# A change to a kernel

A Trainium2 kernel in Tile for eight cores. Each change is traced through the code before it is run; then its result is given, and at the end why.

## The inputs

From the reference program:

~~~python
kernel_name = 'mk_decoder_postln_d1_seqx_r4_e05b19'
~~~

The reference program's inputs, by name, type and shape, before any split over the cores:

~~~text
x: bfloat16 [16, 256, 256]
ctx_1024: bfloat16 [16, 256, 256]
L0_attn_w_attn: bfloat16 [256, 288]
L0_attn_w_proj: bfloat16 [256, 256]
L0_xattn_Wq: bfloat16 [256, 256]
L0_xattn_Wkv: bfloat16 [256, 512]
L0_xattn_Wproj: bfloat16 [256, 256]
L0_xattn_q_gamma: bfloat16 [16]
L0_xattn_k_gamma: bfloat16 [16]
L0_ffn_weights: bfloat16 [256, 256]
L0_ffn_scale: bfloat16 [256]
L0_ffn_bias: bfloat16 [256]
~~~

## The kernel

This version passes the check below.

~~~python
import concourse.bass as bass
from concourse import mybir
from concourse.libnrt import (
    PhysicalAddress,
    get_dma_mask_from_physical,
    logical_to_physical_core_id,
)
F32 = mybir.dt.float32
BF = mybir.dt.bfloat16
AF = mybir.ActivationFunctionType
OP = mybir.AluOpType
AX = mybir.AxisListType
P = 128
D = 256
H = 16
HD = 16
NB = 2
def input_shard_spec():
    return {
        "x": (("core_a", "core_b", "hbm"), None, None),
        "ctx_1024": (("core_a", "core_b", "hbm"), None, None),
    }
def kernel(tc, ins, outs):
    nc = tc.nc
    out = outs[0]
    nc.scalar.preload_act_table_set("natural_log_exp_and_others")
    with tc.sbuf_pool(name="const", bufs=1) as cp, tc.sbuf_pool(
        name="work", bufs=4
    ) as wp, tc.sbuf_pool(name="pp", bufs=8) as pp, tc.psum_pool(
        name="ps", bufs=2
    ) as ps, tc.psum_pool(name="po", bufs=2) as po, tc.psum_pool(name="pm", bufs=2) as pm:
        every = cp.tile([P, 8, 4, D], BF, name="every")
        nc.vector.memset(every[:], 0.0)
        with tc.collective(
            replica_groups=[list(range(8))], shared_outs=[every[:]], sems=4
        ) as cc:
            body(tc, nc, ins, out, cc, every, cp, wp, pp, ps, po, pm)
def body(tc, nc, ins, out, cc, every, cp, wp, pp, ps, po, pm):
    x_sb = cp.tile([P, 4, D], BF, name="x_sb")
    xv = ins["x"].rearrange("b (t p) d -> p (b t) d", p=P)
    w_qkv = cp.tile([P, 2, 288], BF, name="w_qkv")
    c_sb = cp.tile([P, 4, D], BF, name="c_sb")
    cv = ins["ctx_1024"].rearrange("b (t p) d -> p (b t) d", p=P)
    w_p1 = cp.tile([P, 2, D], BF, name="w_p1")
    w_q2 = cp.tile([P, 2, D], BF, name="w_q2")
    w_kv2 = cp.tile([P, 2, 2 * D], BF, name="w_kv2")
    w_p2 = cp.tile([P, 2, D], BF, name="w_p2")
    w_f = cp.tile([P, 2, D], BF, name="w_f")
    g2 = cp.tile([1, 2, HD], BF, name="g2")
    f_sc = cp.tile([1, D], BF, name="f_sc")
    f_b = cp.tile([1, D], BF, name="f_b")
    def wload(eng, t, nm):
        eng.dma_start(out=t[:], in_=ins[nm].rearrange("(c p) n -> p c n", p=P))
    def row(eng, dst, nm):
        eng.dma_start(out=dst, in_=ins[nm].rearrange("(o d) -> o d", o=1))
    nc.sync.dma_start(out=x_sb[:, 0:2, :], in_=xv[:, 0:2, :])
    wload(nc.scalar, w_qkv, "L0_attn_w_attn")
    nc.sync.dma_start(out=x_sb[:, 2:4, :], in_=xv[:, 2:4, :])
    nc.scalar.dma_start(out=c_sb[:], in_=cv[:])
    wload(nc.sync, w_kv2, "L0_xattn_Wkv")
    row(nc.sync, g2[:, 0, :], "L0_xattn_q_gamma")
    row(nc.scalar, g2[:, 1, :], "L0_xattn_k_gamma")
    wload(nc.sync, w_p1, "L0_attn_w_proj")
    wload(nc.sync, w_q2, "L0_xattn_Wq")
    wload(nc.sync, w_f, "L0_ffn_weights")
    wload(nc.sync, w_p2, "L0_xattn_Wproj")
    row(nc.sync, f_sc[:], "L0_ffn_scale")
    row(nc.sync, f_b[:], "L0_ffn_bias")
    ident = cp.tile([P, P], BF, name="ident")
    nc.gpsimd.memset(ident[:], 1.0)
    nc.gpsimd.affine_select(
        out=ident[:], in_=ident[:], pattern=[[-1, P]], compare_op=OP.is_equal,
        fill=0.0, base=0, channel_multiplier=1,
    )
    blk8 = cp.tile([P, 8], F32, name="blk8")
    nc.gpsimd.memset(blk8[:], 1.0)
    nc.gpsimd.affine_select(
        out=blk8[:], in_=blk8[:], pattern=[[-16, 8]], compare_op=OP.is_ge,
        fill=0.0, base=0, channel_multiplier=1,
    )
    nc.gpsimd.affine_select(
        out=blk8[:], in_=blk8[:], pattern=[[16, 8]], compare_op=OP.is_ge,
        fill=0.0, base=15, channel_multiplier=-1,
    )
    meo = cp.tile([P, 2], F32, name="meo")
    b8 = blk8[:].rearrange("p (j e) -> p e j", e=2)
    nc.vector.tensor_reduce(out=meo[:], in_=b8, axis=AX.X, op=OP.add)
    blkc = cp.tile([P, 2, H], BF, name="blkc")
    nc.vector.memset(blkc[:], 0.0)
    for c in range(2):
        nc.vector.tensor_scalar(
            out=blkc[:, c, 8 * c : 8 * c + 8], in0=blk8[:], scalar1=1.0 / HD,
            scalar2=None, op0=OP.mult,
        )
    ones = cp.tile([1, P], BF, name="ones")
    nc.vector.memset(ones[:], 1.0)
    one32 = cp.tile([1, 1], F32, name="one32")
    nc.vector.memset(one32[:], 1.0)
    mhalf = cp.tile([P, 1], F32, name="mhalf")
    nc.vector.memset(mhalf[:], -0.5)
    eps6 = cp.tile([P, 1], F32, name="eps6")
    nc.vector.memset(eps6[:], 1e-6)
    wk_rep = cp.tile([P, 2, P], BF, name="wk_rep")
    for c in range(2):
        nc.vector.tensor_copy(
            out=wk_rep[:, c, :].rearrange("p (j d) -> p j d", d=HD),
            in_=w_qkv[:, c, 256:272].unsqueeze(1).to_broadcast([P, 8, HD]),
        )
    def mm_tile():
        return pm.tile([P, 512], F32, name="mm", tag="mm")
    def mm_tile_bf():
        return pm.tile([P, 1024], BF, name="mmb", tag="mm")
    def transposed(srcs, dst, evac):
        tp = mm_tile_bf()
        n = len(srcs)
        v = tp[:, 0 : 2 * n * P].rearrange("p (c n) -> p c n", c=2)
        for t, src in enumerate(srcs):
            for c in range(2):
                nc.tensor.transpose(
                    v[:, c, t * P : (t + 1) * P], src[:, c * P : (c + 1) * P], ident[:]
                )
        evac(out=dst, in_=v)
    def proj_T(w, c0, srcT, n):
        qp = mm_tile()
        qv = qp[:, 0 : 2 * n].rearrange("p (c n) -> p c n", c=2)
        for c in range(2):
            for k in range(2):
                nc.tensor.matmul(
                    qv[:, c, :], lhsT=w[:, k, c0 + c * P : c0 + (c + 1) * P],
                    rhs=srcT[:, k, :], start=(k == 0), stop=(k == 1),
                )
        return qv
    qT1, ke1, ko1, v1 = {}, {}, {}, {}
    def self_proj(b):
        xT = cp.tile([P, 2, 256], BF, name=f"xT{b}")
        transposed([x_sb[:, 2 * b + i, :] for i in range(2)], xT[:], nc.vector.tensor_copy)
        kp = mm_tile()
        for k in range(2):
            nc.tensor.matmul(
                kp[:, 0:256], lhsT=wk_rep[:, k, :], rhs=xT[:, k, :],
                start=(k == 0), stop=(k == 1),
            )
        ke = cp.tile([P, 256], BF, name=f"ke1{b}")
        ko = cp.tile([P, 256], BF, name=f"ko1{b}")
        nc.vector.tensor_scalar(out=ke[:], in0=kp[:, 0:256], scalar1=meo[:, 0:1], scalar2=None, op0=OP.mult)
        nc.vector.tensor_scalar(out=ko[:], in0=kp[:, 0:256], scalar1=meo[:, 1:2], scalar2=None, op0=OP.mult)
        qv = proj_T(w_qkv, 0, xT, 256)
        q = cp.tile([P, 2, 256], BF, name=f"qT1{b}")
        nc.scalar.copy(out=q[:], in_=qv)
        vp = mm_tile()
        for tt in range(2):
            for k in range(2):
                nc.tensor.matmul(
                    vp[:, tt * 16 : tt * 16 + 16], lhsT=xT[:, k, tt * P : (tt + 1) * P],
                    rhs=w_qkv[:, k, 272:288], start=(k == 0), stop=(k == 1),
                )
        v = cp.tile([P, 2, 17], BF, name=f"v1{b}")
        nc.gpsimd.memset(v[:], 1.0)
        nc.vector.tensor_copy(
            out=v[:, :, 0:16], in_=vp[:, 0:32].rearrange("p (t d) -> p t d", t=2)
        )
        qT1[b], ke1[b], ko1[b], v1[b] = q, ke, ko, v
    def rms_rstd(srcT, nt, tag):
        sq = wp.tile([P, 2, nt * P], BF, name="sq", tag="sq" + tag)
        nc.gpsimd.tensor_tensor(out=sq[:], in0=srcT, in1=srcT, op=OP.mult)
        sp = mm_tile()
        for tt in range(nt):
            for c in range(2):
                nc.tensor.matmul(
                    sp[:, tt * 16 : tt * 16 + 16], lhsT=sq[:, c, tt * P : (tt + 1) * P],
                    rhs=blkc[:, c, :], start=(c == 0), stop=(c == 1),
                )
        lnv = wp.tile([P, nt * H], F32, name="lnv", tag="lnv" + tag)
        nc.scalar.activation(out=lnv[:], in_=sp[:, 0 : nt * H], func=AF.Ln, bias=eps6[:])
        rs = wp.tile([P, nt * H], BF, name="rs", tag="rs" + tag)
        nc.scalar.activation(out=rs[:], in_=lnv[:], func=AF.Exp, scale=-0.5)
        rx = wp.tile([P, nt, 2, P], BF, name="rx", tag="rx" + tag)
        nc.gpsimd.tensor_copy(
            out=rx[:].rearrange("p t c (h d) -> p (t c h) d", d=HD),
            in_=rs[:].unsqueeze(2).to_broadcast([P, nt * H, HD]),
        )
        rp = mm_tile()
        rv = rp[:, 0 : 2 * nt * P].rearrange("p (c n) -> p c n", c=2)
        for tt in range(nt):
            for c in range(2):
                nc.tensor.matmul(
                    rv[:, c, tt * P : (tt + 1) * P], lhsT=rx[:, tt, c, :], rhs=ident[:],
                    start=True, stop=True,
                )
        return rv
    gmeo = cp.tile([P, 2], F32, name="gmeo")
    def gamma_prep():
        grow = cp.tile([1, 8, HD], F32, name="grow")
        gpr = cp.tile([1, HD], F32, name="gpr")
        nc.vector.tensor_tensor(out=gpr[:], in0=g2[:, 0, :], in1=g2[:, 1, :], op=OP.mult)
        nc.vector.tensor_copy(out=grow[:], in_=gpr[:].unsqueeze(1).to_broadcast([1, 8, HD]))
        gp = mm_tile()
        nc.tensor.matmul(
            gp[:, 0:1], lhsT=grow[:].rearrange("o j d -> o (j d)"), rhs=one32[:],
            start=True, stop=True,
        )
        gcol = cp.tile([P, 1], F32, name="gcol")
        nc.vector.tensor_copy(out=gcol[:], in_=gp[:, 0:1])
        nc.vector.tensor_scalar(
            out=gmeo[:], in0=meo[:], scalar1=gcol[:], scalar2=None, op0=OP.mult
        )
    ke2, ko2, v2 = {}, {}, {}
    def ctx_side(b):
        cT = cp.tile([P, 2, 256], BF, name=f"cT{b}")
        transposed([c_sb[:, 2 * b + i, :] for i in range(2)], cT[:], nc.vector.tensor_copy)
        kv = proj_T(w_kv2, 0, cT, 256)
        ksb = wp.tile([P, 2, 256], BF, name="ksb", tag="ksb")
        nc.vector.tensor_copy(out=ksb[:], in_=kv)
        rv = rms_rstd(ksb[:], 2, "k")
        kh = wp.tile([P, 2, 256], BF, name="kh", tag="kh")
        nc.vector.tensor_tensor(out=kh[:], in0=ksb[:], in1=rv, op=OP.mult)
        ke = cp.tile([P, 2, 256], BF, name=f"ke2{b}")
        ko = cp.tile([P, 2, 256], BF, name=f"ko2{b}")
        nc.vector.tensor_scalar(out=ke[:], in0=kh[:], scalar1=gmeo[:, 0:1], scalar2=None, op0=OP.mult)
        nc.vector.tensor_scalar(out=ko[:], in0=kh[:], scalar1=gmeo[:, 1:2], scalar2=None, op0=OP.mult)
        v = cp.tile([P, 2, H, 17], BF, name=f"v2{b}")
        nc.gpsimd.memset(v[:], 1.0)
        vp = mm_tile()
        for tt in range(2):
            for k in range(2):
                nc.tensor.matmul(
                    vp[:, tt * 256 : tt * 256 + 256], lhsT=cT[:, k, tt * P : (tt + 1) * P],
                    rhs=w_kv2[:, k, 256:512], start=(k == 0), stop=(k == 1),
                )
        nc.vector.tensor_copy(
            out=v[:, :, :, 0:16], in_=vp[:].rearrange("p (t h d) -> p t h d", t=2, d=HD)
        )
        ke2[b], ko2[b], v2[b] = ke, ko, v
    wfT = cp.tile([P, 2, D], BF, name="wfT")
    def ffn_prep():
        sp = mm_tile()
        for c in range(2):
            nc.tensor.matmul(
                sp[:, c : c + 1], lhsT=f_sc[:, c * P : (c + 1) * P], rhs=ones[:, 0:1],
                start=True, stop=True,
            )
        fsc32 = cp.tile([P, 2], F32, name="fsc32")
        nc.vector.tensor_copy(out=fsc32[:], in_=sp[:, 0:2])
        ws = cp.tile([P, 2, D], BF, name="ws")
        nc.vector.tensor_scalar(
            out=ws[:], in0=w_f[:], scalar1=0.0, scalar2=2.0, op0=OP.is_ge, op1=OP.mult
        )
        ws2 = cp.tile([P, 2, D], BF, name="ws2")
        for c in range(2):
            nc.vector.tensor_scalar(
                out=ws2[:, c, :], in0=ws[:, c, :], scalar1=1.0, scalar2=fsc32[:, c : c + 1],
                op0=OP.subtract, op1=OP.mult,
            )
        transposed([ws2[:, 0, :], ws2[:, 1, :]], wfT[:], nc.vector.tensor_copy)
    def ln_apply(r, dst):
        st = wp.tile([P, 6], F32, name="st", tag="st")
        nc.vector.bn_stats(out=st[:], in_=r)
        mv = wp.tile([P, 2], F32, name="mv", tag="mv")
        nc.vector.bn_aggr(out=mv[:], in_=st[:])
        rstd = wp.tile([P, 1], F32, name="rstd", tag="rstd")
        ve = wp.tile([P, 1], F32, name="ve", tag="ve")
        nc.vector.tensor_scalar(
            out=ve[:], in0=mv[:, 1:2], scalar1=1e-5, scalar2=None, op0=OP.add
        )
        nc.gpsimd.tensor_tensor(out=rstd[:], in0=ve[:], in1=mhalf[:], op=OP.pow)
        nc.vector.tensor_scalar(
            out=dst, in0=r, scalar1=mv[:, 0:1], scalar2=rstd[:], op0=OP.subtract, op1=OP.mult
        )
    x1 = [cp.tile([P, D], BF, name=f"x1_{t}") for t in range(4)]
    x2 = [cp.tile([P, D], BF, name=f"x2_{t}") for t in range(4)]
    out_sb = cp.tile([P, 4, D], BF, name="out_sb")
    def finish(o, t, w_p, res, dst):
        ov = o[:, 0 : H * 17].rearrange("p (h e) -> p h e", e=17)
        linv = wp.tile([P, H], F32, name="linv", tag="linv")
        nc.vector.reciprocal(out=linv[:], in_=ov[:, :, 16])
        y = wp.tile([P, D], BF, name="y", tag="y")
        nc.vector.tensor_tensor(
            out=y[:].rearrange("p (h d) -> p h d", d=HD), in0=ov[:, :, 0:16],
            in1=linv[:].unsqueeze(2).to_broadcast([P, H, HD]), op=OP.mult,
        )
        yT = wp.tile([P, 2, P], BF, name="yT", tag="yT")
        transposed([y[:]], yT[:], nc.vector.tensor_copy)
        pr = mm_tile()
        nc.tensor.matmul(pr[:, 0:D], lhsT=ident[:], rhs=res, start=True, stop=False)
        for k in range(2):
            nc.tensor.matmul(
                pr[:, 0:D], lhsT=yT[:, k, :], rhs=w_p[:, k, :], start=False, stop=(k == 1)
            )
        ln_apply(pr[:, 0:D], dst)
    def attention(qt, kts, q, ke, ko, vx, causal):
        o = po.tile([P, 512], F32, name="o", tag="o")
        n = 0
        for kt in kts:
            for g in range(2):
                s = ps.tile([P, 2, 4, P], F32, name="s", tag="s")
                for c in range(2):
                    for e in range(2):
                        for jj in range(2):
                            rows = slice(64 * g + 32 * jj, 64 * g + 32 * jj + 32)
                            nc.tensor.matmul(
                                s[:, jj, 2 * c + e, :],
                                lhsT=(ke, ko)[e](c)[rows, kt * P : (kt + 1) * P],
                                rhs=q(c, rows), start=True, stop=True,
                                tile_position=(rows.start, 0),
                            )
                p = pp.tile([P, 2, 4, P], BF, name="p", tag="p")
                nc.scalar.activation(out=p[:], in_=s[:], func=AF.Exp, scale=0.25)
                if causal and kt == qt:
                    pv = p[:].rearrange("p j a n -> p (j a) n")
                    nc.gpsimd.affine_select(
                        out=pv, in_=pv, pattern=[[0, 8], [1, P]],
                        compare_op=OP.is_ge, fill=0.0, base=0, channel_multiplier=-1,
                    )
                for jj in range(2):
                    for c in range(2):
                        for e in range(2):
                            h = 8 * c + 2 * (2 * g + jj) + e
                            nc.tensor.matmul(
                                o[:, h * 17 : h * 17 + 17], lhsT=p[:, jj, 2 * c + e, :],
                                rhs=vx(kt, h), start=(n == 0),
                                stop=(kt == kts[-1] and n >= 16 * (len(kts) - 1)),
                                skip_group_check=True,
                            )
                            n += 1
        return o
    def self_att(b, qt):
        return attention(
            qt, [0] if qt == 0 else [1, 0],
            lambda c, rows: qT1[b][rows, c, qt * P : (qt + 1) * P],
            lambda c: ke1[b], lambda c: ko1[b], lambda kt, h: v1[b][:, kt, :], True,
        )
    qh = {}
    def x_prep(t):
        x1T = wp.tile([P, 2, P], BF, name="x1T", tag="x1T")
        transposed([x1[t][:]], x1T[:], nc.vector.tensor_copy)
        qv = proj_T(w_q2, 0, x1T, P)
        qsb = wp.tile([P, 2, P], BF, name="qsb", tag="qsb")
        nc.vector.tensor_copy(out=qsb[:], in_=qv)
        rv = rms_rstd(qsb[:], 1, "q")
        q = cp.tile([P, 2, P], BF, name=f"qh{t}")
        nc.vector.tensor_tensor(out=q[:], in0=qsb[:], in1=rv, op=OP.mult)
        qh[t] = q
    def cross_att(b, qt):
        t = 2 * b + qt
        return attention(
            qt, [0, 1], lambda c, rows: qh[t][rows, c, :],
            lambda c: ke2[b][:, c, :], lambda c: ko2[b][:, c, :],
            lambda kt, h: v2[b][:, kt, h, :], False,
        )
    def ffn(t):
        x2T = wp.tile([P, 2, P], BF, name="x2T", tag="x2T")
        transposed([x2[t][:]], x2T[:], nc.vector.tensor_copy)
        yp = mm_tile()
        nc.tensor.matmul(yp[:, 0:D], lhsT=ones[:], rhs=f_b[:], start=True, stop=False)
        for k in range(2):
            nc.tensor.matmul(
                yp[:, 0:D], lhsT=x2T[:, k, :], rhs=wfT[:, k, :], start=False, stop=(k == 1)
            )
        z = wp.tile([P, D], BF, name="z", tag="z")
        nc.vector.tensor_scalar(
            out=z[:], in0=yp[:, 0:D], scalar1=100.0, scalar2=-100.0, op0=OP.min, op1=OP.max
        )
        r = wp.tile([P, D], F32, name="r", tag="r")
        nc.vector.tensor_tensor(out=r[:], in0=z[:], in1=x2[t][:], op=OP.add)
        ln_apply(r[:], out_sb[:, t, :])
    ov = out.rearrange("(r b) (t p) d -> p r (b t) d", r=8, p=P)
    def send(t):
        for arm in tc.SwitchCoreId([mybir.EngineType.Pool], n=256):
            rank = arm.logical % 8
            node = arm.node_id_4
            phys0 = logical_to_physical_core_id(arm.logical - rank, node, trn_type="TRN2")
            pa = PhysicalAddress.from_phys(phys0, node_id=node)
            if rank == 0:
                cc.wait_entry_barrier(synchronizes=[every[:, :, t, :]])
                n = 0
                for r in range(1, 8):
                    ps_ = logical_to_physical_core_id(arm.logical + r, node, trn_type="TRN2")
                    n += bin(get_dma_mask_from_physical(ps_, phys0)).count("1")
                cc.wait_inc(cc.sems[t], n, acquire=[every[:, :, t, :]])
            else:
                mask = get_dma_mask_from_physical(int(arm) % 128, phys0)
                cc.remote_dma(
                    every[:, rank, t, :], out_sb[:, t, :], remote_sem=cc.sems[t],
                    pid=pa.pnc, routing_id=pa.rid, dma_engine_mask=mask,
                )
        nc.sync.dma_start(out=ov[:, 0, t, :], in_=out_sb[:, t, :])
        nc.sync.dma_start(out=ov[:, 1:8, t, :], in_=every[:, 1:8, t, :])
    def fin1(b, qt, o):
        t = 2 * b + qt
        finish(o, t, w_p1, x_sb[:, t, :], x1[t][:])
        x_prep(t)
    def fin2(b, qt, o):
        t = 2 * b + qt
        finish(o, t, w_p2, x1[t][:], x2[t][:])
        ffn(t)
    self_proj(0)
    o00 = self_att(0, 0)
    o01 = self_att(0, 1)
    fin1(0, 0, o00)
    self_proj(1)
    fin1(0, 1, o01)
    gamma_prep()
    ctx_side(0)
    o10 = self_att(1, 0)
    fin1(1, 0, o10)
    o11 = self_att(1, 1)
    fin1(1, 1, o11)
    ctx_side(1)
    ffn_prep()
    for t in range(4):
        b, qt = t // 2, t % 2
        o = cross_att(b, qt)
        fin2(b, qt, o)
        send(t)
~~~

## The check

Each version is built for the chip and then run in the instruction-level simulator with its race detector on. The run must end, and the outputs must be finite and agree with the reference within bounds. A version can fail by a data race, a semaphore race, a deadlock, NaN or inf, wrong values, a read of memory that it has not written, or a refusal by the build. The simulator fills memory that was never written with NaN and refuses most reads of bytes that still belong to an earlier tile. Tile gives a tile its slot at its first write; tiles of one tag take their slots in the order in which the code first writes them, while other ready work may be reordered; a deadlock over slots is found when the kernel is built.

## Change 1, to the kernel above

~~~diff
--- before.py
+++ after.py
@@ -28,13 +28,18 @@
         name="work", bufs=4
     ) as wp, tc.sbuf_pool(name="pp", bufs=8) as pp, tc.psum_pool(
         name="ps", bufs=2
-    ) as ps, tc.psum_pool(name="po", bufs=2) as po, tc.psum_pool(name="pm", bufs=2) as pm:
+    ) as ps, tc.psum_pool(name="po", bufs=1) as po, tc.psum_pool(name="pm", bufs=3) as pm:
         every = cp.tile([P, 8, 4, D], BF, name="every")
-        nc.vector.memset(every[:], 0.0)
         with tc.collective(
             replica_groups=[list(range(8))], shared_outs=[every[:]], sems=4
         ) as cc:
-            body(tc, nc, ins, out, cc, every, cp, wp, pp, ps, po, pm)
+            with tc.manual_schedule(
+                engines={
+                    mybir.EngineType.PE, mybir.EngineType.Activation,
+                    mybir.EngineType.DVE, mybir.EngineType.Pool,
+                }
+            ):
+                body(tc, nc, ins, out, cc, every, cp, wp, pp, ps, po, pm)
 def body(tc, nc, ins, out, cc, every, cp, wp, pp, ps, po, pm):
     x_sb = cp.tile([P, 4, D], BF, name="x_sb")
     xv = ins["x"].rearrange("b (t p) d -> p (b t) d", p=P)
@@ -82,9 +87,10 @@
         out=blk8[:], in_=blk8[:], pattern=[[16, 8]], compare_op=OP.is_ge,
         fill=0.0, base=15, channel_multiplier=-1,
     )
-    meo = cp.tile([P, 2], F32, name="meo")
-    b8 = blk8[:].rearrange("p (j e) -> p e j", e=2)
-    nc.vector.tensor_reduce(out=meo[:], in_=b8, axis=AX.X, op=OP.add)
+    mk4 = cp.tile([P, 4], F32, name="mk4")
+    nc.vector.tensor_reduce(
+        out=mk4[:], in_=blk8[:].rearrange("p (a j) -> p j a", a=2), axis=AX.X, op=OP.add
+    )
     blkc = cp.tile([P, 2, H], BF, name="blkc")
     nc.vector.memset(blkc[:], 0.0)
     for c in range(2):
@@ -92,6 +98,8 @@
             out=blkc[:, c, 8 * c : 8 * c + 8], in0=blk8[:], scalar1=1.0 / HD,
             scalar2=None, op0=OP.mult,
         )
+    mean_w = cp.tile([P, P], BF, name="mean_w")
+    nc.vector.memset(mean_w[:], 1.0 / D)
     ones = cp.tile([1, P], BF, name="ones")
     nc.vector.memset(ones[:], 1.0)
     one32 = cp.tile([1, 1], F32, name="one32")
@@ -100,12 +108,6 @@
     nc.vector.memset(mhalf[:], -0.5)
     eps6 = cp.tile([P, 1], F32, name="eps6")
     nc.vector.memset(eps6[:], 1e-6)
-    wk_rep = cp.tile([P, 2, P], BF, name="wk_rep")
-    for c in range(2):
-        nc.vector.tensor_copy(
-            out=wk_rep[:, c, :].rearrange("p (j d) -> p j d", d=HD),
-            in_=w_qkv[:, c, 256:272].unsqueeze(1).to_broadcast([P, 8, HD]),
-        )
     def mm_tile():
         return pm.tile([P, 512], F32, name="mm", tag="mm")
     def mm_tile_bf():
@@ -130,39 +132,59 @@
                     rhs=srcT[:, k, :], start=(k == 0), stop=(k == 1),
                 )
         return qv
-    qT1, ke1, ko1, v1 = {}, {}, {}, {}
+    qT1, k1, v1, xT = {}, {}, {}, {}
+    for b in range(NB):
+        v1[b] = cp.tile([P, 2, 17], BF, name=f"v1{b}")
+        nc.gpsimd.memset(v1[b][:], 1.0)
+    v2 = {}
+    for b in range(NB):
+        v2[b] = cp.tile([P, 2, H, 17], BF, name=f"v2{b}")
+        nc.gpsimd.memset(v2[b][:], 1.0)
+    wk_rep = cp.tile([P, 2, P], BF, name="wk_rep")
+    nc.scalar.copy(
+        out=wk_rep[:].rearrange("p c (j d) -> p c j d", d=HD),
+        in_=w_qkv[:, :, 256:272].unsqueeze(2).to_broadcast([P, 2, 8, HD]),
+    )
     def self_proj(b):
-        xT = cp.tile([P, 2, 256], BF, name=f"xT{b}")
-        transposed([x_sb[:, 2 * b + i, :] for i in range(2)], xT[:], nc.vector.tensor_copy)
+        x_ = cp.tile([P, 2, 256], BF, name=f"xT{b}")
+        xT[b] = x_
+        transposed([x_sb[:, 2 * b + i, :] for i in range(2)], x_[:], nc.vector.tensor_copy)
+        yield
         kp = mm_tile()
         for k in range(2):
             nc.tensor.matmul(
-                kp[:, 0:256], lhsT=wk_rep[:, k, :], rhs=xT[:, k, :],
-                start=(k == 0), stop=(k == 1),
-            )
-        ke = cp.tile([P, 256], BF, name=f"ke1{b}")
-        ko = cp.tile([P, 256], BF, name=f"ko1{b}")
-        nc.vector.tensor_scalar(out=ke[:], in0=kp[:, 0:256], scalar1=meo[:, 0:1], scalar2=None, op0=OP.mult)
-        nc.vector.tensor_scalar(out=ko[:], in0=kp[:, 0:256], scalar1=meo[:, 1:2], scalar2=None, op0=OP.mult)
-        qv = proj_T(w_qkv, 0, xT, 256)
+                kp[:, 0:256],
+                lhsT=wk_rep[:, k, :],
+                rhs=x_[:, k, :], start=(k == 0), stop=(k == 1),
+            )
+        kk = cp.tile([P, 4, 256], BF, name=f"k1{b}")
+        ksb = wp.tile([P, 256], BF, name="k1sb", tag="k1sb")
+        nc.vector.tensor_copy(out=ksb[:], in_=kp[:, 0:256])
+        for j in range(4):
+            nc.vector.tensor_scalar(
+                out=kk[:, j, :], in0=ksb[:], scalar1=mk4[:, j : j + 1], scalar2=None, op0=OP.mult
+            )
+        yield
+        qv = proj_T(w_qkv, 0, x_, 256)
         q = cp.tile([P, 2, 256], BF, name=f"qT1{b}")
         nc.scalar.copy(out=q[:], in_=qv)
+        yield
         vp = mm_tile()
         for tt in range(2):
             for k in range(2):
                 nc.tensor.matmul(
-                    vp[:, tt * 16 : tt * 16 + 16], lhsT=xT[:, k, tt * P : (tt + 1) * P],
+                    vp[:, tt * 16 : tt * 16 + 16], lhsT=x_[:, k, tt * P : (tt + 1) * P],
                     rhs=w_qkv[:, k, 272:288], start=(k == 0), stop=(k == 1),
                 )
-        v = cp.tile([P, 2, 17], BF, name=f"v1{b}")
-        nc.gpsimd.memset(v[:], 1.0)
         nc.vector.tensor_copy(
-            out=v[:, :, 0:16], in_=vp[:, 0:32].rearrange("p (t d) -> p t d", t=2)
-        )
-        qT1[b], ke1[b], ko1[b], v1[b] = q, ke, ko, v
-    def rms_rstd(srcT, nt, tag):
+            out=v1[b][:, :, 0:16], in_=vp[:, 0:32].rearrange("p (t d) -> p t d", t=2)
+        )
+        qT1[b], k1[b] = q, kk
+    def square(src, nt, tag):
         sq = wp.tile([P, 2, nt * P], BF, name="sq", tag="sq" + tag)
-        nc.gpsimd.tensor_tensor(out=sq[:], in0=srcT, in1=srcT, op=OP.mult)
+        nc.gpsimd.tensor_tensor(out=sq[:], in0=src, in1=src, op=OP.mult)
+        return sq
+    def rms_rs(sq, nt, bias, tag):
         sp = mm_tile()
         for tt in range(nt):
             for c in range(2):
@@ -171,14 +193,18 @@
                     rhs=blkc[:, c, :], start=(c == 0), stop=(c == 1),
                 )
         lnv = wp.tile([P, nt * H], F32, name="lnv", tag="lnv" + tag)
-        nc.scalar.activation(out=lnv[:], in_=sp[:, 0 : nt * H], func=AF.Ln, bias=eps6[:])
         rs = wp.tile([P, nt * H], BF, name="rs", tag="rs" + tag)
-        nc.scalar.activation(out=rs[:], in_=lnv[:], func=AF.Exp, scale=-0.5)
         rx = wp.tile([P, nt, 2, P], BF, name="rx", tag="rx" + tag)
-        nc.gpsimd.tensor_copy(
-            out=rx[:].rearrange("p t c (h d) -> p (t c h) d", d=HD),
-            in_=rs[:].unsqueeze(2).to_broadcast([P, nt * H, HD]),
-        )
+        def act():
+            nc.scalar.activation(out=lnv[:], in_=sp[:, 0 : nt * H], func=AF.Ln, bias=bias)
+            nc.scalar.activation(out=rs[:], in_=lnv[:], func=AF.Exp, scale=-0.5)
+            nc.gpsimd.tensor_copy(
+                out=rx[:].rearrange("p t c (h d) -> p (t c h) d", d=HD),
+                in_=rs[:].unsqueeze(2).to_broadcast([P, nt * H, HD]),
+            )
+        late.append(act)
+        return rx
+    def rms_spread(rx, nt):
         rp = mm_tile()
         rv = rp[:, 0 : 2 * nt * P].rearrange("p (c n) -> p c n", c=2)
         for tt in range(nt):
@@ -188,12 +214,13 @@
                     start=True, stop=True,
                 )
         return rv
-    gmeo = cp.tile([P, 2], F32, name="gmeo")
+    gmk = cp.tile([P, 4], F32, name="gmk")
     def gamma_prep():
         grow = cp.tile([1, 8, HD], F32, name="grow")
         gpr = cp.tile([1, HD], F32, name="gpr")
         nc.vector.tensor_tensor(out=gpr[:], in0=g2[:, 0, :], in1=g2[:, 1, :], op=OP.mult)
         nc.vector.tensor_copy(out=grow[:], in_=gpr[:].unsqueeze(1).to_broadcast([1, 8, HD]))
+        yield
         gp = mm_tile()
         nc.tensor.matmul(
             gp[:, 0:1], lhsT=grow[:].rearrange("o j d -> o (j d)"), rhs=one32[:],
@@ -202,24 +229,18 @@
         gcol = cp.tile([P, 1], F32, name="gcol")
         nc.vector.tensor_copy(out=gcol[:], in_=gp[:, 0:1])
         nc.vector.tensor_scalar(
-            out=gmeo[:], in0=meo[:], scalar1=gcol[:], scalar2=None, op0=OP.mult
-        )
-    ke2, ko2, v2 = {}, {}, {}
+            out=gmk[:], in0=mk4[:], scalar1=gcol[:], scalar2=None, op0=OP.mult
+        )
+    k2 = {}
     def ctx_side(b):
         cT = cp.tile([P, 2, 256], BF, name=f"cT{b}")
         transposed([c_sb[:, 2 * b + i, :] for i in range(2)], cT[:], nc.vector.tensor_copy)
+        yield
         kv = proj_T(w_kv2, 0, cT, 256)
         ksb = wp.tile([P, 2, 256], BF, name="ksb", tag="ksb")
         nc.vector.tensor_copy(out=ksb[:], in_=kv)
-        rv = rms_rstd(ksb[:], 2, "k")
-        kh = wp.tile([P, 2, 256], BF, name="kh", tag="kh")
-        nc.vector.tensor_tensor(out=kh[:], in0=ksb[:], in1=rv, op=OP.mult)
-        ke = cp.tile([P, 2, 256], BF, name=f"ke2{b}")
-        ko = cp.tile([P, 2, 256], BF, name=f"ko2{b}")
-        nc.vector.tensor_scalar(out=ke[:], in0=kh[:], scalar1=gmeo[:, 0:1], scalar2=None, op0=OP.mult)
-        nc.vector.tensor_scalar(out=ko[:], in0=kh[:], scalar1=gmeo[:, 1:2], scalar2=None, op0=OP.mult)
-        v = cp.tile([P, 2, H, 17], BF, name=f"v2{b}")
-        nc.gpsimd.memset(v[:], 1.0)
+        sq = square(ksb[:], 2, "k")
+        yield
         vp = mm_tile()
         for tt in range(2):
             for k in range(2):
@@ -228,10 +249,23 @@
                     rhs=w_kv2[:, k, 256:512], start=(k == 0), stop=(k == 1),
                 )
         nc.vector.tensor_copy(
-            out=v[:, :, :, 0:16], in_=vp[:].rearrange("p (t h d) -> p t h d", t=2, d=HD)
-        )
-        ke2[b], ko2[b], v2[b] = ke, ko, v
+            out=v2[b][:, :, :, 0:16], in_=vp[:].rearrange("p (t h d) -> p t h d", t=2, d=HD)
+        )
+        yield
+        rx = rms_rs(sq, 2, eps6[:], "k")
+        yield
+        yield
+        rv = rms_spread(rx, 2)
+        kh = wp.tile([P, 2, 256], BF, name="kh", tag="kh")
+        nc.vector.tensor_tensor(out=kh[:], in0=ksb[:], in1=rv, op=OP.mult)
+        kk = cp.tile([P, 4, 2, 256], BF, name=f"k2{b}")
+        k2[b] = kk
+        for j in range(4):
+            (nc.vector if j < 3 else nc.gpsimd).tensor_scalar(
+                out=kk[:, j, :, :], in0=kh[:], scalar1=gmk[:, j : j + 1], scalar2=None, op0=OP.mult
+            )
     wfT = cp.tile([P, 2, D], BF, name="wfT")
+    wqc = cp.tile([P, 2, D], BF, name="wqc")
     def ffn_prep():
         sp = mm_tile()
         for c in range(2):
@@ -251,8 +285,20 @@
                 out=ws2[:, c, :], in0=ws[:, c, :], scalar1=1.0, scalar2=fsc32[:, c : c + 1],
                 op0=OP.subtract, op1=OP.mult,
             )
+        yield
         transposed([ws2[:, 0, :], ws2[:, 1, :]], wfT[:], nc.vector.tensor_copy)
-    def ln_apply(r, dst):
+    def center_prep():
+        mp = mm_tile()
+        for k in range(2):
+            nc.tensor.matmul(
+                mp[:, 0:D], lhsT=mean_w[:], rhs=w_q2[:, k, :], start=(k == 0), stop=(k == 1)
+            )
+        for k in range(2):
+            nc.vector.tensor_tensor(
+                out=wqc[:, k, :], in0=w_q2[:, k, :], in1=mp[:, 0:D], op=OP.subtract
+            )
+        yield
+    def ln_stats(r):
         st = wp.tile([P, 6], F32, name="st", tag="st")
         nc.vector.bn_stats(out=st[:], in_=r)
         mv = wp.tile([P, 2], F32, name="mv", tag="mv")
@@ -263,13 +309,16 @@
             out=ve[:], in0=mv[:, 1:2], scalar1=1e-5, scalar2=None, op0=OP.add
         )
         nc.gpsimd.tensor_tensor(out=rstd[:], in0=ve[:], in1=mhalf[:], op=OP.pow)
+        return mv, ve, rstd
+    def ln_apply(r, mv, rstd, dst):
         nc.vector.tensor_scalar(
             out=dst, in0=r, scalar1=mv[:, 0:1], scalar2=rstd[:], op0=OP.subtract, op1=OP.mult
         )
     x1 = [cp.tile([P, D], BF, name=f"x1_{t}") for t in range(4)]
     x2 = [cp.tile([P, D], BF, name=f"x2_{t}") for t in range(4)]
     out_sb = cp.tile([P, 4, D], BF, name="out_sb")
-    def finish(o, t, w_p, res, dst):
+    qh = {}
+    def normalised(o):
         ov = o[:, 0 : H * 17].rearrange("p (h e) -> p h e", e=17)
         linv = wp.tile([P, H], F32, name="linv", tag="linv")
         nc.vector.reciprocal(out=linv[:], in_=ov[:, :, 16])
@@ -278,91 +327,53 @@
             out=y[:].rearrange("p (h d) -> p h d", d=HD), in0=ov[:, :, 0:16],
             in1=linv[:].unsqueeze(2).to_broadcast([P, H, HD]), op=OP.mult,
         )
-        yT = wp.tile([P, 2, P], BF, name="yT", tag="yT")
-        transposed([y[:]], yT[:], nc.vector.tensor_copy)
+        return y
+    def project(yT, w_p, res):
         pr = mm_tile()
         nc.tensor.matmul(pr[:, 0:D], lhsT=ident[:], rhs=res, start=True, stop=False)
         for k in range(2):
             nc.tensor.matmul(
                 pr[:, 0:D], lhsT=yT[:, k, :], rhs=w_p[:, k, :], start=False, stop=(k == 1)
             )
-        ln_apply(pr[:, 0:D], dst)
-    def attention(qt, kts, q, ke, ko, vx, causal):
-        o = po.tile([P, 512], F32, name="o", tag="o")
-        n = 0
-        for kt in kts:
-            for g in range(2):
-                s = ps.tile([P, 2, 4, P], F32, name="s", tag="s")
-                for c in range(2):
-                    for e in range(2):
-                        for jj in range(2):
-                            rows = slice(64 * g + 32 * jj, 64 * g + 32 * jj + 32)
-                            nc.tensor.matmul(
-                                s[:, jj, 2 * c + e, :],
-                                lhsT=(ke, ko)[e](c)[rows, kt * P : (kt + 1) * P],
-                                rhs=q(c, rows), start=True, stop=True,
-                                tile_position=(rows.start, 0),
-                            )
-                p = pp.tile([P, 2, 4, P], BF, name="p", tag="p")
-                nc.scalar.activation(out=p[:], in_=s[:], func=AF.Exp, scale=0.25)
-                if causal and kt == qt:
-                    pv = p[:].rearrange("p j a n -> p (j a) n")
-                    nc.gpsimd.affine_select(
-                        out=pv, in_=pv, pattern=[[0, 8], [1, P]],
-                        compare_op=OP.is_ge, fill=0.0, base=0, channel_multiplier=-1,
-                    )
-                for jj in range(2):
-                    for c in range(2):
-                        for e in range(2):
-                            h = 8 * c + 2 * (2 * g + jj) + e
-                            nc.tensor.matmul(
-                                o[:, h * 17 : h * 17 + 17], lhsT=p[:, jj, 2 * c + e, :],
-                                rhs=vx(kt, h), start=(n == 0),
-                                stop=(kt == kts[-1] and n >= 16 * (len(kts) - 1)),
-                                skip_group_check=True,
-                            )
-                            n += 1
-        return o
-    def self_att(b, qt):
-        return attention(
-            qt, [0] if qt == 0 else [1, 0],
-            lambda c, rows: qT1[b][rows, c, qt * P : (qt + 1) * P],
-            lambda c: ke1[b], lambda c: ko1[b], lambda kt, h: v1[b][:, kt, :], True,
-        )
-    qh = {}
-    def x_prep(t):
-        x1T = wp.tile([P, 2, P], BF, name="x1T", tag="x1T")
-        transposed([x1[t][:]], x1T[:], nc.vector.tensor_copy)
-        qv = proj_T(w_q2, 0, x1T, P)
+        return pr[:, 0:D]
+    def self_chain(t, o):
+        y = normalised(o)
+        yield
+        yT = wp.tile([P, 2, P], BF, name="yT", tag="yT")
+        transposed([y[:]], yT[:], nc.vector.tensor_copy)
+        yield
+        b, qt = t // 2, t % 2
+        rp = mm_tile()
+        rv = rp[:, 0:256].rearrange("p (c n) -> p c n", c=2)
+        for c in range(2):
+            nc.tensor.matmul(
+                rv[:, c, :], lhsT=ident[:], rhs=xT[b][:, c, qt * P : (qt + 1) * P],
+                start=True, stop=False,
+            )
+            for k in range(2):
+                nc.tensor.matmul(
+                    rv[:, c, :], lhsT=w_p1[:, k, c * P : (c + 1) * P], rhs=yT[:, k, :],
+                    start=False, stop=(k == 1),
+                )
+        rT = wp.tile([P, 2, P], BF, name="rT", tag="rT")
+        nc.vector.tensor_copy(out=rT[:], in_=rv)
+        yield
+        qv = proj_T(wqc, 0, rT, P)
+        r = project(yT, w_p1, x_sb[:, t, :])
         qsb = wp.tile([P, 2, P], BF, name="qsb", tag="qsb")
         nc.vector.tensor_copy(out=qsb[:], in_=qv)
-        rv = rms_rstd(qsb[:], 1, "q")
+        sq = square(qsb[:], 1, "q")
+        mv, ve, rstd = ln_stats(r)
+        eb = wp.tile([P, 1], F32, name="eb", tag="eb")
+        nc.vector.tensor_scalar(out=eb[:], in0=ve[:], scalar1=1e-6, scalar2=None, op0=OP.mult)
+        yield
+        rx = rms_rs(sq, 1, eb[:], "q")
+        ln_apply(r, mv, rstd, x1[t][:])
+        yield
+        rv2 = rms_spread(rx, 1)
         q = cp.tile([P, 2, P], BF, name=f"qh{t}")
-        nc.vector.tensor_tensor(out=q[:], in0=qsb[:], in1=rv, op=OP.mult)
+        nc.vector.tensor_tensor(out=q[:], in0=qsb[:], in1=rv2, op=OP.mult)
         qh[t] = q
-    def cross_att(b, qt):
-        t = 2 * b + qt
-        return attention(
-            qt, [0, 1], lambda c, rows: qh[t][rows, c, :],
-            lambda c: ke2[b][:, c, :], lambda c: ko2[b][:, c, :],
-            lambda kt, h: v2[b][:, kt, h, :], False,
-        )
-    def ffn(t):
-        x2T = wp.tile([P, 2, P], BF, name="x2T", tag="x2T")
-        transposed([x2[t][:]], x2T[:], nc.vector.tensor_copy)
-        yp = mm_tile()
-        nc.tensor.matmul(yp[:, 0:D], lhsT=ones[:], rhs=f_b[:], start=True, stop=False)
-        for k in range(2):
-            nc.tensor.matmul(
-                yp[:, 0:D], lhsT=x2T[:, k, :], rhs=wfT[:, k, :], start=False, stop=(k == 1)
-            )
-        z = wp.tile([P, D], BF, name="z", tag="z")
-        nc.vector.tensor_scalar(
-            out=z[:], in0=yp[:, 0:D], scalar1=100.0, scalar2=-100.0, op0=OP.min, op1=OP.max
-        )
-        r = wp.tile([P, D], F32, name="r", tag="r")
-        nc.vector.tensor_tensor(out=r[:], in0=z[:], in1=x2[t][:], op=OP.add)
-        ln_apply(r[:], out_sb[:, t, :])
     ov = out.rearrange("(r b) (t p) d -> p r (b t) d", r=8, p=P)
     def send(t):
         for arm in tc.SwitchCoreId([mybir.EngineType.Pool], n=256):
@@ -385,30 +396,134 @@
                 )
         nc.sync.dma_start(out=ov[:, 0, t, :], in_=out_sb[:, t, :])
         nc.sync.dma_start(out=ov[:, 1:8, t, :], in_=every[:, 1:8, t, :])
-    def fin1(b, qt, o):
-        t = 2 * b + qt
-        finish(o, t, w_p1, x_sb[:, t, :], x1[t][:])
-        x_prep(t)
-    def fin2(b, qt, o):
-        t = 2 * b + qt
-        finish(o, t, w_p2, x1[t][:], x2[t][:])
-        ffn(t)
-    self_proj(0)
-    o00 = self_att(0, 0)
-    o01 = self_att(0, 1)
-    fin1(0, 0, o00)
-    self_proj(1)
-    fin1(0, 1, o01)
-    gamma_prep()
-    ctx_side(0)
-    o10 = self_att(1, 0)
-    fin1(1, 0, o10)
-    o11 = self_att(1, 1)
-    fin1(1, 1, o11)
-    ctx_side(1)
-    ffn_prep()
-    for t in range(4):
-        b, qt = t // 2, t % 2
-        o = cross_att(b, qt)
-        fin2(b, qt, o)
+    def cross_chain(t, o):
+        last = t == 3
+        y = normalised(o)
+        yield
+        yT = wp.tile([P, 2, P], BF, name="yT", tag="yT")
+        transposed([y[:]], yT[:], nc.vector.tensor_copy)
+        yield
+        r = project(yT, w_p2, x1[t][:])
+        mv, ve, rstd = ln_stats(r)
+        yield
+        ln_apply(r, mv, rstd, x2[t][:])
+        yield
+        x2T = wp.tile([P, 2, P], BF, name="x2T", tag="x2T")
+        transposed([x2[t][:]], x2T[:], nc.vector.tensor_copy)
+        yield
+        yp = mm_tile()
+        nc.tensor.matmul(yp[:, 0:D], lhsT=ones[:], rhs=f_b[:], start=True, stop=False)
+        for k in range(2):
+            nc.tensor.matmul(
+                yp[:, 0:D], lhsT=x2T[:, k, :], rhs=wfT[:, k, :], start=False, stop=(k == 1)
+            )
+        z = wp.tile([P, D], BF, name="z", tag="z")
+        nc.vector.tensor_scalar(
+            out=z[:], in0=yp[:, 0:D], scalar1=100.0, scalar2=-100.0, op0=OP.min, op1=OP.max
+        )
+        r2 = wp.tile([P, D], F32, name="r", tag="r")
+        (nc.vector if last else nc.gpsimd).tensor_tensor(out=r2[:], in0=z[:], in1=x2[t][:], op=OP.add)
+        yield
+        mv, ve, rstd = ln_stats(r2[:])
+        yield
+        ln_apply(r2[:], mv, rstd, out_sb[:, t, :])
         send(t)
+    class Unit:
+        def __init__(self, cross, t):
+            self.cross, self.t = cross, t
+            self.b, self.qt = t // 2, t % 2
+            self.kts = [0, 1] if cross else ([0] if self.qt == 0 else [1, 0])
+            self.o, self.n = None, 0
+    units = [Unit(False, t) for t in range(4)] + [Unit(True, t) for t in range(4)]
+    groups = [(u, kt, g) for u in units for kt in u.kts for g in range(2)]
+    s_of, p_of = {}, {}
+    def qk(i):
+        u, kt, g = groups[i]
+        s = ps.tile([P, 2, 4, P], F32, name="s", tag="s")
+        s_of[i] = s
+        for c in range(2):
+            for e in range(2):
+                j = 2 * g + e
+                for rg in range(2):
+                    rows = slice(64 * rg, 64 * rg + 64)
+                    if u.cross:
+                        lhsT = k2[u.b][rows, j, c, kt * P : (kt + 1) * P]
+                        rhs = qh[u.t][rows, c, :]
+                    else:
+                        lhsT = k1[u.b][rows, j, kt * P : (kt + 1) * P]
+                        rhs = qT1[u.b][rows, c, u.qt * P : (u.qt + 1) * P]
+                    nc.tensor.matmul(
+                        s[:, rg, 2 * c + e, :], lhsT=lhsT, rhs=rhs, start=True, stop=True,
+                        tile_position=(64 * rg, 0),
+                    )
+    def masked(i):
+        u, kt, g = groups[i]
+        return not u.cross and kt == u.qt
+    def softmax_exp(i):
+        p = pp.tile([P, 2, 4, P], BF, name="p", tag="p")
+        p_of[i] = p
+        nc.scalar.activation(out=p[:], in_=s_of.pop(i)[:], func=AF.Exp, scale=0.25)
+        if masked(i):
+            pv = p[:].rearrange("p j a n -> p (j a) n")
+            nc.gpsimd.affine_select(
+                out=pv, in_=pv, pattern=[[0, 8], [1, P]],
+                compare_op=OP.is_ge, fill=0.0, base=0, channel_multiplier=-1,
+            )
+    def pv(i):
+        u, kt, g = groups[i]
+        if u.o is None:
+            u.o = po.tile([P, 512], F32, name="o", tag="o")
+        total = 16 * len(u.kts)
+        p = p_of.pop(i)
+        for rg in range(2):
+            for c in range(2):
+                for e in range(2):
+                    h = 8 * c + 4 * rg + 2 * g + e
+                    nc.tensor.matmul(
+                        u.o[:, h * 17 : h * 17 + 17], lhsT=p[:, rg, 2 * c + e, :],
+                        rhs=v2[u.b][:, kt, h, :] if u.cross else v1[u.b][:, kt, :],
+                        start=(u.n == 0), stop=(u.n >= total - 16), skip_group_check=True,
+                    )
+                    u.n += 1
+        return u if u.n == total else None
+    late = []
+    active = []
+    starts = {
+        0: [lambda: self_proj(1), center_prep],
+        2: [gamma_prep],
+        3: [lambda: ctx_side(0)],
+        9: [lambda: ctx_side(1)],
+        14: [ffn_prep],
+    }
+    def step():
+        for gen in list(active):
+            try:
+                next(gen)
+            except StopIteration:
+                active.remove(gen)
+    for _ in self_proj(0):
+        pass
+    qk(0)
+    qk(1)
+    pending = []
+    i = 0
+    while i < len(groups) or pending or active:
+        for make in starts.get(i, []):
+            active.append(make())
+        step()
+        done = []
+        while pending and pending[0][1] <= i:
+            u = pv(pending.pop(0)[0])
+            if u is not None:
+                done.append(u)
+        if i < len(groups):
+            softmax_exp(i)
+            pending.append((i, i + (2 if masked(i) else 1)))
+        for f in late:
+            f()
+        late.clear()
+        if i + 2 < len(groups):
+            qk(i + 2)
+        for u in done:
+            active.append((cross_chain if u.cross else self_chain)(u.t, u.o))
+        i += 1
~~~

### Trace

1. The hunks, in order.
- Pools: `po` goes from 2 to 1 and `pm` from 2 to 3. `nc.vector.memset(every[:], 0.0)` is deleted. `body` moves inside `tc.manual_schedule` for PE, Activation, DVE and Pool.
- Masks: `meo` [P,2] becomes `mk4` [P,4]. `mean_w` is new, and `wk_rep` is now built by one ScalarE copy.
- `self_proj` becomes a generator writing `k1` [P,4,256]. `v1` and `v2` are memset early.
- `rms_rstd` is split into `square`, `rms_rs` (with a deferred `act`) and `rms_spread`. `gmeo` becomes `gmk`.
- `ctx_side` becomes a generator writing `k2` [P,4,2,256]. `center_prep` writes `wqc`.
- `ln_apply` is split. `self_chain` and `cross_chain` replace `finish`, `x_prep` and `ffn`. `send` is unchanged.
- A driver loop with `qk`, `softmax_exp`, `pv`, `starts` and `step` replaces the straight calls.

2. PSUM space. `s` is 2·4·128·4 = 4096 B, two banks, times 2 bufs = 4 banks. `po` takes 1 and `pm` 3. The total is 8 of 8, so it fits.

3. Row tiles. `s[:, rg, 2 * c + e, :]` puts rg=0 in the first bank and rg=1 in the second, with `tile_position=(64 * rg, 0)`. Could two row tiles meet in one bank? The Trainium skill's PSUM page says row tiles of one mode writing one bank × quadrant collide. Each `rg` plane is exactly 2048 B, so the row tiles use different banks. Closed.

4. Head arithmetic. `"p (a j) -> p j a", a=2` sums blk8 columns j and j+4, so `mk4[p,j]` is 1 where (p//16)%4 = j. In rows 64·rg..64·rg+63 the surviving block is head 4·rg+j with j = 2g+e, which matches `h = 8 * c + 4 * rg + 2 * g + e`. For c=1, rg=1, g=1, e=1, h = 15. All 16 heads are hit once per kt.

5. The `o` tile with one buffer. Can a new unit's first `pv` precede the old unit's `normalised`? Groups: unit 0 is 0–1, unit 1 is 2–5, unit 2 is 6–7, unit 3 is 8–11, and cross units are 12–27 in fours. Masked groups become ready at i+2, others at i+1.
- Unit 0 ends at trip 3 and group 2 comes at trip 4. `step()` runs `normalised` first in trip 4.
- Trip 5 pops groups 3 and 4, both unit 1. Unit 1 ends at trip 6 and group 6 comes at 8.
- Unit 2 ends at 9 and group 8 comes at 10. Unit 3 ends at 12 and group 12 comes at 13.
- Cross units end at 16, 20, 24 and 28, with successors one trip later.
The old tile's reads always come first in program order.

6. Producers before `qk`.
- `self_proj(1)` ends at trip 3; `qk(6)` is issued in trip 4.
- `gamma_prep` ends at trip 3. `ctx_side(0)` starts at 3 and writes `k2[0]` at 8. `self_chain(0)` runs trips 4–9, setting `qh[0]` at 9. `qk(12)` is in trip 10.
- `qh[1]` is at 12 for `qk(16)` in 14. `ctx_side(1)` ends at 14 and `qh[2]` at 15, for `qk(20)` in 18. `qh[3]` is at 18 for `qk(24)` in 22.
- `ffn_prep` ends at 15; the first `wfT` use is trip 22. `wqc` is written in trip 0.
No dictionary lookup or tile read runs ahead of its writer.

7. The `mm` tag, 3 slots. `r = project(...)` holds its slot across a yield until `ln_apply`. Could a later tile need that slot before `ln_apply` in DVE order?
- Trips 7–8: after `pr`, `ctx_side(0)` takes `rp` and the chain takes `sp`, then `ln_apply` comes.
- Trips 10–11: `kv`, then `sp`, then `ln_apply`.
- Trips 13–14: `rp`, then `sp`, then `ln_apply`.
- Trips 16–17: only `sp`.
At most two tiles follow `pr`, so three slots suffice even under strict rotation. `sp` waits for the deferred Ln, which follows `softmax_exp(i)`; that needs `s` from two trips back, so ACT does not depend on later PE work. No cycle.

8. The recast query. (r − mean)·Wq equals r·(Wq − column mean), and `mean_w` of 1/256 with two K-chunks gives that mean in every partition. Dropping rstd changes the epsilon to 1e-6·(var+1e-5), which is `eb` from `ve`. `rT` is xT plus the projection in transposed form, and each c group finishes before the next `start=True`. The result is equivalent up to bf16 rounding.

9. Accumulation in `u.o`. Only `u.n == 0` starts. The first_mm rule on the PSUM page clears the bank's bits, later columns overwrite, and the second kt adds. The stop range is the last 16 matmuls, one per head.

10. Operands. Pool's `tensor_scalar` for j=3 and the `z + x2` add read SBUF only. `wqc` takes one PSUM input. `eb` and `gmk` are F32 [P,1] columns in SBUF. `late` is bound before any generator body runs. All are legal.

11. Pool order around `send`. Rank 0's Pool waits in `cc.wait_inc` while its later `pow` work queues behind. The other ranks' chains do not contain a wait on rank 0's later work in the printed lines, so their sends can proceed. The internals of the entry barrier are not printed.

12. The removed memset. Who writes `every` before it is read? Only rank 0 is the target: `phys0` is the destination core, and the `else` arm writes `every[:, rank, t, :]` there. After the switch, outside any arm, each core runs `nc.sync.dma_start(out=ov[:, 1:8, t, :], in_=every[:, 1:8, t, :])`.
- On rank 0 the wait on `cc.sems[t]` with `acquire` covers ranks 1–7 for that t, so all those bytes have arrived.
- On ranks 1–7 no `wait_inc` runs and no core writes their `every`. The old memset was the only writer there. Those 7·256·2 = 3584 B per partition per t are now untouched.

13. Does anything discard that read? Nothing gates the DMA by rank. Untouched SBUF holds NaN in the simulator, so on ranks 1–7 NaN goes into rows 1–7 of their `out`. Those ranks' outputs were already not the full answer before (their own block in row 0, zeros elsewhere), which suggests that only rank 0's values are compared. Whether finiteness is tested on every rank is not printed, but a finite test on any of their outputs or copies would meet NaN.

14. Weighing. The schedule, slots, banks and algebra all close. The one fault is certain on every schedule: seven cores copy never-written `every` to `out`, first at `send(0)`. It shows as NaN unless those ranks are ignored altogether. The forecast is a failure by NaN, with a substantial chance of passing if only rank 0's output counts.

Verdict before the run: it produces NaN or inf (chance of passing: 42 in 100).

### Result

The version read memory that it had not written, or went out of bounds.

~~~text
concourse.bass_interp.WorkerFailure: Worker process crashed during simulation: 3 (exit code 1), 6 (exit code 1)
Worker 3 raised RuntimeError: Attempt to read data for sbuf tensor every_113 (id: 6) accessed memory that's uninitialized
(The other workers' errors are in this exception's `raised`, and on stderr.)
~~~

## Trying a fix

Step 12 found this fault: worker 3's uninitialized read of `every_113` is the ungated copy from `every[:, 1:8, t, :]`. Worker 6's text is cut; likely the same. Restoring the deleted zero fill before `tc.collective` supplies defined bytes on every core without changing the schedule.

~~~diff
--- before.py
+++ after.py
@@ -31,4 +31,5 @@
     ) as ps, tc.psum_pool(name="po", bufs=1) as po, tc.psum_pool(name="pm", bufs=3) as pm:
         every = cp.tile([P, 8, 4, D], BF, name="every")
+        nc.vector.memset(every[:], 0.0)
         with tc.collective(
             replica_groups=[list(range(8))], shared_outs=[every[:]], sems=4
~~~

The fill covers all 8·4·256 elements per partition on every core and stands ahead of the collective, so rank 0 has its bytes filled before peers send, as in the passing kernel. It adds no tile and leaves PSUM at 8 of 8 banks. The first failure may have hidden a race or wrong values in the new schedule or the recast query, but the trace closed those, so a pass is likely. Chance of passing: 88 in 100.

The patched version passed the check.

The run confirms that the zero fill alone cures the refused read and that no second fault stopped the run; it was not run on a chip. Worker 6's reason remains a guess. "without changing the schedule" is too strong: the fill adds one VectorE instruction, and accesses to `every` follow it. It gives up the change's removal of that fill. Running the copy from `every` on rank 0 only would also remove the refused read, but it would leave rows 1–7 of `out` unwritten on the other ranks.

## Why change 1 failed

The deciding rule is the check's: a `dma_start` may not read bytes of its core's own SBUF that nothing has written. A write into rank 0's `every` does not define the tile of the same name on another core. Before the change the memset ran on all eight cores and protected the copy that stands outside every arm.

On a chip, without that fill, ranks 1 to 7 would copy leftover bytes into their own `out`. The passing runs had zeros from `every` there, so those outputs are likely not compared with the full answer, and likely only the checker objects; not run.

The trace in hindsight. The place and cause were right; the predicted symptom was not. Step 12 decided it.

Step 13 is false in "NaN goes into rows 1–7 of their `out`", and step 14 repeats it as "a failure by NaN": the simulator refused the read itself. Step 14 is therefore also false in "It shows as NaN unless those ranks are ignored altogether": the refused read ends the run whether or not their outputs count.

Step 11 is false in "Rank 0's Pool waits in `cc.wait_inc` while its later `pow` work queues behind": by default that call executes nothing and holds no engine; later accesses of the acquired buffer wait.

Step 13's doubt about which ranks count is settled only in part: the patched version passes with zeros copied from `every` on ranks 1 to 7, which agrees with comparing rank 0's values alone, but it does not show whether finiteness is tested on every rank.

To carry over. When a change deletes the initial memset of a shared receive buffer, list for each rank who still writes it, and check that every read, inside or outside the rank arms, finds bytes that some core has already written into the reading core's own buffer.
